# Moving the layer-norm statistics of one early token chunk from VectorE bn_stats to ScalarE accumulating activations

A Trainium2 kernel in raw Bass, reviewed for correctness before it was run.

## The reference

~~~python
import numpy as np
import jax
import jax.numpy as jnp
def _softmax(x, axis=-1):
    return jax.nn.softmax(x, axis=axis)
def _gelu(x):
    return jax.nn.gelu(x, approximate=True)
def _silu(x):
    return jax.nn.silu(x)
def _sigmoid(x):
    return jax.nn.sigmoid(x)
def _layernorm(x, axis=-1, eps=1e-05):
    m = jnp.mean(x, axis=axis, keepdims=True)
    v = jnp.var(x, axis=axis, keepdims=True)
    return (x - m) / jnp.sqrt(v + eps)
def _scatter_add(tgt, idx, src, axis=0):
    return tgt.at[idx].add(src)
def _segment_sum(src, seg, n):
    return jax.ops.segment_sum(src, seg, n)
kernel_name = 'mk_xattn_ffn_d1_seqx_r8_4775ad'
def setup_inputs(seed: int=0):
    np.random.seed(seed)
    _w = jnp.asarray
    def _rec_inputs():
        import jax
        import jax.numpy as jnp
        _rk = jax.random.key(seed)
        x = 0.0003765 + 1 * jax.random.normal(jax.random.fold_in(_rk, 1), (128, 64, 128), jnp.float32)
        _lenS = 64 - jax.random.randint(jax.random.fold_in(_rk, 7), (128,), 0, max(1, 64 // 4) + 1, jnp.int32)
        _lenS2 = 64 - jax.random.randint(jax.random.fold_in(_rk, 8), (128,), 0, max(1, 64 // 4) + 1, jnp.int32)
        _ctx_1024P = jax.random.normal(jax.random.fold_in(_rk, 11), (128, 16, 128), jnp.float32)
        _ctx_1024c = jax.random.dirichlet(jax.random.fold_in(_rk, 511), 0.3 * jnp.ones((16,), jnp.float32), (128, 64))
        _ctx_1024t = jnp.einsum('bsk,bkd->bsd', _ctx_1024c, _ctx_1024P)
        _ctx_1024t = _ctx_1024t * jax.lax.rsqrt(jnp.mean(jnp.square(_ctx_1024t)) + 1e-12) * 0.953939
        ctx_1024 = -0.000292821 + 1.00034 * (_ctx_1024t + 0.3 * jax.random.normal(jax.random.fold_in(_rk, 611), (128, 64, 128), jnp.float32))
        return (x, ctx_1024)
    x, ctx_1024 = _rec_inputs()
    def _L0_xattn_setup():
        import jax, jax.numpy as jnp
        import numpy as np
        NUM_HEADS = 16
        def _split_heads(x, num_heads):
            B, S, H = x.shape
            dh = H // num_heads
            return x.reshape(B, S, dh, num_heads).transpose(0, 3, 1, 2)
        key = jax.random.key(seed)
        ks = jax.random.split(key, 11)
        B, S, D, H = (2, 256, 128, 128)
        s = lambda k, shape, scale=1.0: jax.random.normal(k, shape, dtype=jnp.float32) * scale
        return {'KEY': s(ks[0], (B, S, D)), 'VALUE': s(ks[1], (B, S, D)), 'QUERY': s(ks[2], (B, S, D)), 'Wk_w': s(ks[3], (H, D), 0.02), 'Wk_b': s(ks[4], (H,), 0.02), 'Wq_w': s(ks[5], (H, D), 0.02), 'Wq_b': s(ks[6], (H,), 0.02), 'Wv_w': s(ks[7], (H, D), 0.02), 'Wv_b': s(ks[8], (H,), 0.02), 'Wo_w': s(ks[9], (H, H), 0.02), 'Wo_b': s(ks[10], (H,), 0.02)}
    _L0_xattn_all = _L0_xattn_setup()
    _L0_xattn_in = {k: v for k, v in _L0_xattn_all.items() if k in ('Wk_w', 'Wk_b', 'Wq_w', 'Wq_b', 'Wv_w', 'Wv_b', 'Wo_w', 'Wo_b')}
    del _L0_xattn_all
    def _L0_ffn_setup():
        import jax, jax.numpy as jnp
        import numpy as np
        GROUP = 16
        EPS = 1e-05
        def _dequant(q, scale):
            w = q.astype(jnp.float32) / 7.5 - 1.0
            return w * jnp.repeat(scale, GROUP, axis=1)
        def _qlora_linear(x, q, scale, bias, la, lb):
            w = _dequant(q, scale)
            base = jnp.einsum('btd,od->bto', x, w) + bias
            lora = jnp.einsum('btr,or->bto', jnp.einsum('btd,rd->btr', x, la), lb)
            return base + lora
        def _layernorm(x, g, b):
            mu = jnp.mean(x, axis=-1, keepdims=True)
            var = jnp.mean(jnp.square(x - mu), axis=-1, keepdims=True)
            return (x - mu) * jax.lax.rsqrt(var + EPS) * g + b
        key = jax.random.key(seed)
        ks = jax.random.split(key, 6)
        D, R, B, T = (128, 32, 8, 512)
        x = jax.random.normal(ks[0], (B, T, D), dtype=jnp.float32)
        qweights = jax.random.randint(ks[1], (6, D, D), 0, 16, dtype=jnp.int32)
        scales = jax.random.uniform(ks[2], (6, D, D // GROUP), dtype=jnp.float32)
        biases = jax.random.normal(ks[3], (6, D), dtype=jnp.float32) * 0.02
        lora_a = jax.random.normal(ks[4], (6, R, D), dtype=jnp.float32) * 0.02
        lora_b = jax.random.normal(ks[5], (6, D, R), dtype=jnp.float32) * 0.02
        ln_gamma = jnp.ones((3, D), dtype=jnp.float32)
        ln_beta = jnp.zeros((3, D), dtype=jnp.float32)
        return {'x': x, 'qweights': qweights, 'scales': scales, 'biases': biases, 'lora_a': lora_a, 'lora_b': lora_b, 'ln_gamma': ln_gamma, 'ln_beta': ln_beta}
    _L0_ffn_all = _L0_ffn_setup()
    _L0_ffn_in = {k: v for k, v in _L0_ffn_all.items() if k in ('qweights', 'scales', 'biases', 'lora_a', 'lora_b', 'ln_gamma', 'ln_beta')}
    del _L0_ffn_all
    return {'x': x, 'ctx_1024': ctx_1024, 'L0_xattn_Wk_w': _L0_xattn_in['Wk_w'], 'L0_xattn_Wk_b': _L0_xattn_in['Wk_b'], 'L0_xattn_Wq_w': _L0_xattn_in['Wq_w'], 'L0_xattn_Wq_b': _L0_xattn_in['Wq_b'], 'L0_xattn_Wv_w': _L0_xattn_in['Wv_w'], 'L0_xattn_Wv_b': _L0_xattn_in['Wv_b'], 'L0_xattn_Wo_w': _L0_xattn_in['Wo_w'], 'L0_xattn_Wo_b': _L0_xattn_in['Wo_b'], 'L0_ffn_qweights': _L0_ffn_in['qweights'], 'L0_ffn_scales': _L0_ffn_in['scales'], 'L0_ffn_biases': _L0_ffn_in['biases'], 'L0_ffn_lora_a': _L0_ffn_in['lora_a'], 'L0_ffn_lora_b': _L0_ffn_in['lora_b'], 'L0_ffn_ln_gamma': _L0_ffn_in['ln_gamma'], 'L0_ffn_ln_beta': _L0_ffn_in['ln_beta']}
def reference(x, ctx_1024, L0_xattn_Wk_w, L0_xattn_Wk_b, L0_xattn_Wq_w, L0_xattn_Wq_b, L0_xattn_Wv_w, L0_xattn_Wv_b, L0_xattn_Wo_w, L0_xattn_Wo_b, L0_ffn_qweights, L0_ffn_scales, L0_ffn_biases, L0_ffn_lora_a, L0_ffn_lora_b, L0_ffn_ln_gamma, L0_ffn_ln_beta):
    import jax
    import jax.numpy as jnp
    def _L0_xattn_ref(KEY, VALUE, QUERY, Wk_w, Wk_b, Wq_w, Wq_b, Wv_w, Wv_b, Wo_w, Wo_b):
        import jax, jax.numpy as jnp
        import numpy as np
        NUM_HEADS = 16
        def _split_heads(x, num_heads):
            B, S, H = x.shape
            dh = H // num_heads
            return x.reshape(B, S, dh, num_heads).transpose(0, 3, 1, 2)
        nh = NUM_HEADS
        k = _split_heads(KEY @ Wk_w.T + Wk_b, nh)
        q = _split_heads(QUERY @ Wq_w.T + Wq_b, nh)
        v = _split_heads(VALUE @ Wv_w.T + Wv_b, nh)
        dh = q.shape[-1]
        score = jnp.einsum('bhij,bhkj->bhik', k, q) / jnp.sqrt(jnp.asarray(dh, k.dtype))
        attn = jax.nn.softmax(score, axis=1)
        out = jnp.einsum('bhik,bhij->bhjk', attn, v)
        B = out.shape[0]
        out = out.transpose(0, 2, 1, 3).reshape(B, -1, out.shape[-1]).transpose(0, 2, 1)
        res = out @ Wo_w.T + Wo_b
        return res
    def _L0_ffn_ref(x, qweights, scales, biases, lora_a, lora_b, ln_gamma, ln_beta):
        import jax, jax.numpy as jnp
        import numpy as np
        GROUP = 16
        EPS = 1e-05
        def _dequant(q, scale):
            w = q.astype(jnp.float32) / 7.5 - 1.0
            return w * jnp.repeat(scale, GROUP, axis=1)
        def _qlora_linear(x, q, scale, bias, la, lb):
            w = _dequant(q, scale)
            base = jnp.einsum('btd,od->bto', x, w) + bias
            lora = jnp.einsum('btr,or->bto', jnp.einsum('btd,rd->btr', x, la), lb)
            return base + lora
        def _layernorm(x, g, b):
            mu = jnp.mean(x, axis=-1, keepdims=True)
            var = jnp.mean(jnp.square(x - mu), axis=-1, keepdims=True)
            return (x - mu) * jax.lax.rsqrt(var + EPS) * g + b
        h = x
        for blk in range(3):
            i0, i1 = (2 * blk, 2 * blk + 1)
            y = _qlora_linear(h, qweights[i0], scales[i0], biases[i0], lora_a[i0], lora_b[i0])
            y = _layernorm(y, ln_gamma[blk], ln_beta[blk])
            y = jax.nn.gelu(y, approximate=False)
            y = _qlora_linear(y, qweights[i1], scales[i1], biases[i1], lora_a[i1], lora_b[i1])
            h = y + h
        return h
    x = x + _L0_xattn_ref(ctx_1024, ctx_1024, _layernorm(x, axis=-1), L0_xattn_Wk_w, L0_xattn_Wk_b, L0_xattn_Wq_w, L0_xattn_Wq_b, L0_xattn_Wv_w, L0_xattn_Wv_b, L0_xattn_Wo_w, L0_xattn_Wo_b)
    x = x + _L0_ffn_ref(_layernorm(x, axis=-1), L0_ffn_qweights, L0_ffn_scales, L0_ffn_biases, L0_ffn_lora_a, L0_ffn_lora_b, L0_ffn_ln_gamma, L0_ffn_ln_beta)
    return x
_drawn_inputs = setup_inputs
def setup_inputs(seed=0):
    import zlib
    import numpy as np
    out = dict(_drawn_inputs(seed))
    spreads = {'L0_ffn_ln_gamma': (1.0, 0.2), 'L0_ffn_ln_beta': (0.0, 0.1)}
    factors = {'L0_xattn_Wk_w': 8.0,
     'L0_xattn_Wk_b': 8.0,
     'L0_xattn_Wq_w': 8.0,
     'L0_xattn_Wq_b': 8.0,
     'L0_xattn_Wv_b': 2.728,
     'L0_ffn_biases': 5.181,
     'L0_ffn_lora_a': 5.257,
     'L0_ffn_lora_b': 5.344}
    for name, (base, spread) in spreads.items():
        noise = np.random.default_rng([zlib.crc32(name.encode()), seed]).standard_normal(out[name].shape)
        drawn = base * np.exp(spread * noise) if base else spread * noise
        out[name] = jnp.asarray(drawn.astype(out[name].dtype))
    for name, factor in factors.items():
        out[name] = (out[name] * factor).astype(out[name].dtype)
    return out
~~~

## The kernel before

This version passed the check below.

Parts that the change does not touch are left out, as marked.

~~~python
from contextlib import ExitStack
import concourse.bass as bass
from concourse import mybir
F32 = mybir.dt.float32
F16 = mybir.dt.float16
BF16 = mybir.dt.bfloat16
I32 = mybir.dt.int32
ALU = mybir.AluOpType
ACT = mybir.ActivationFunctionType
AX_X = mybir.AxisListType.X
AX_XY = mybir.AxisListType.XY
BATCH, SEQ, D = 128, 64, 128
HEADS = 16
DH = D // HEADS
TOKENS = BATCH * SEQ
P = 128
TILE = P
CHUNK = 512
TPC = CHUNK // TILE
ADJ = 2
BANDS = HEADS // ADJ
NCHUNK = TOKENS // CHUNK
PPC = CHUNK // (2 * SEQ)
GROUPS = 4
SLOTS = HEADS // GROUPS
ROWS_PER_SLOT = DH * 2 * 2
GROUP = 16
NSC = D // GROUP
RANK = 32
NLIN = 6
NBLK = 3
EPS = 1e-5
SCALE = 1.0 / (DH ** 0.5)
STACK_DMAS = SLOTS + 2
ROW_BQ, ROW_BK, ROW_BV, ROW_BO = 0, 1, 2, 3
ROW_BL = 4
ROW_GAMMA = ROW_BL + NLIN
ROW_BETA = ROW_GAMMA + NBLK
NROWS = ROW_BETA + NBLK
BIAS_ROWS = [ROW_BV, ROW_BO, ROW_BL, ROW_BL + 2, ROW_BL + 4]
STAGES = 8
EARLY = {"PE": {1: (14, 1), 2: (15, 0)},
         "DVE": {2: (15, 1)},
         "ACT": {1: (14, 1), 2: (15, 2), 4: (16, 2)},
         "POOL": {2: (15, 1), 3: (16, 0), 4: (16, 2)}}
FIRST_STEP = 5
AHEAD = 3
X_STATS = {0: (12, 2), 1: (13, 1), 2: (14, 0)}
X_VARIANCES = {0: (12, 3), 1: (13, 2), 2: (14, 1)}
X_SCALES = {0: (13, 0), 1: (13, 3), 2: (14, 2)}
X_SCALED = [{0: (13, 3), 1: (14, 1), 2: (15, 0)}, {0: (14, 0), 1: (14, 2), 2: (15, 1)}]
def build(nc, x, ctx_in, wk, bk, wq, bq, wv, bv, wo, bo, qw, qs, qb, la, lb, gamma, beta, out):
    x_t = x.rearrange("b s d -> (b s) d").rearrange("(c t p) d -> c p t d", t=TPC, p=P)
    ctx_t = ctx_in.rearrange("b s d -> (b s) d").rearrange("(c t p) d -> c p t d", t=TPC, p=P)
    out_t = out.rearrange("b s d -> (b s) d").rearrange("(c t p) d -> c p t d", t=TPC, p=P)
    q_dram = nc.dram_tensor("q_parts", [NCHUNK, P, 2, 2 * CHUNK], F16, kind="Internal").ap()
    k_dram = nc.dram_tensor("k_parts", [NCHUNK, P, 2, CHUNK], F16, kind="Internal").ap()
    with ExitStack() as es:
        def sb(name, shape, dt=F32):
            return es.enter_context(nc.sbuf_tensor(name, shape, dt))
        def ps(name, shape, dt=F32):
            return es.enter_context(nc.psum_tensor(name, shape, dt))
        def sem(name):
            return es.enter_context(nc.semaphore(name))
        ident = sb("ident", [P, P])
        ident_bf = sb("ident_bf", [P, P], BF16)
        neg_ident = sb("neg_ident", [P, P], F16)
        minus_half = sb("minus_half", [P, 2 * TPC])
        w_in = {k: sb("w_in_" + k, [P, P]) for k in "qkvo"}
        rows = sb("rows", [NROWS, P])
        rows_h = sb("rows_h", [NROWS, P])
        qw_in = sb("qw_in", [P, NLIN, P], I32)
        qs_in = sb("qs_in", [P, NLIN, NSC])
        la_in = sb("la_in", [RANK, NLIN, D])
        lb_in = sb("lb_in", [P, NLIN, RANK])
        wq_sum = sb("wq_sum", [P, 1])
        wq_mean = sb("wq_mean", [P, 1])
        wq_c = sb("wq_c", [P, P])
        w_t = {k: sb("w_t_" + k, [P, P]) for k in "qkv"}
        wo_split = sb("wo_split", [P, 2, 2, P])
        wo_t = sb("wo_t", [P, 2, 2, P])
        cols = sb("cols", [P, NROWS])
        cols_h = sb("cols_h", [P, NROWS])
        row_mid = sb("row_mid", [NROWS, P], BF16)
        row_r1 = sb("row_r1", [NROWS, P])
        row_r2 = sb("row_r2", [NROWS, P])
        bias3 = sb("bias3", [P, P], BF16)
        bias3_h = sb("bias3_h", [P, P], BF16)
        pick = sb("pick", [P, NROWS], BF16)
        pick_a = sb("pick_a", [P, NROWS])
        pick_row = sb("pick_row", [P, len(BIAS_ROWS), P], BF16)
        w_deq = sb("w_deq", [P, NLIN, P])
        lb_t = sb("lb_t", [RANK, NLIN, P])
        lin_t = sb("lin_t", [P, NLIN, P])
        centre = sb("centre", [P, P])
        fold = sb("fold", [P, 3])
        la_mean = sb("la_mean", [RANK, 2])
        row_mean = sb("row_mean", [NROWS, 3])
        rows_c = sb("rows_c", [NROWS, P])
        neg_last = sb("neg_last", [P, P])
        one_col = sb("one_col", [P, 1])
        res_cols = sb("res_cols", [P, 2])
        seed = sb("seed", [P, 2, P])
        x_all = sb("x_all", [P, NCHUNK, TPC, D])
        ctx_sb = [sb(f"ctx_sb{i}", [P, TPC, D]) for i in range(2)]
        stats = sb("stats", [P, TPC, 6])
        agg = sb("agg", [P, 4, TPC])
        veps4 = sb("veps4", [P, TPC])
        half_rstd = sb("half_rstd", [P, TPC])
        xln = sb("xln", [P, TPC, D])
        xln_t = sb("xln_t", [P, CHUNK])
        ctx_tr = [sb(f"ctx_tr{i}", [P, CHUNK]) for i in range(2)]
        parts = [sb(f"parts{i}", [P, 2, 2, CHUNK], F16) for i in range(2)]
        k_stack = [sb(f"k_stack{i}", [P, GROUPS, CHUNK], F16) for i in range(2)]
        q_stack = [sb(f"q_stack{i}", [P, GROUPS, 2, CHUNK], F16) for i in range(2)]
        v_diag = [sb(f"v_diag{i}", [P, PPC * HEADS * 32]) for i in range(2)]
        negmax = [sb(f"negmax{i}", [P, SEQ], BF16) for i in range(2)]
        probs = [sb(f"probs{i}", [P, BANDS, SEQ, ADJ]) for i in range(4)]
        zsum = [sb(f"zsum{i}", [P, SEQ]) for i in range(2)]
        rz = [sb(f"rz{i}", [P, SEQ]) for i in range(4)]
        att_t = [sb(f"att_t{i}", [P, 2, CHUNK // 2]) for i in range(2)]
        st2 = [None] + [sb(f"st2_{v}", [P, 2 * TPC if v == 1 else TPC, 6]) for v in range(1, 4)]
        ag2 = [None] + [sb(f"ag2_{v}", [P, 4, 2 * TPC if v == 1 else TPC]) for v in range(1, 4)]
        ve2 = [None] + [sb(f"ve2_{v}", [P, 2 * TPC if v == 1 else TPC]) for v in range(1, 4)]
        nm2 = sb("nm2", [P, TPC])
        rs2 = [None] + [sb(f"rs2_{v}", [P, 2 * TPC if v == 1 else TPC]) for v in range(1, 4)]
        nmr2 = sb("nmr2", [P, TPC])
        x_rs = [sb(f"x_rs{i}", [P, TPC]) for i in range(2)]
        x_nmr = [sb(f"x_nmr{i}", [P, TPC]) for i in range(2)]
        z = [[sb(f"z{v}_{i}", [P, TPC, D]) for i in range(2 if v == 0 else 1)] for v in range(4)]
# ... lines 131 to 134 left out
        wo_ps = ps("wo_ps", [P, CHUNK])
        work0 = ps("work0", [P, CHUNK])
        work1 = ps("work1", [P, CHUNK])
        bank = [score_ps[0][:, 0:CHUNK], score_ps[0][:, CHUNK:], score_ps[1][:, 0:CHUNK], score_ps[1][:, CHUNK:],
                att_ps[:, :], wo_ps[:, :], work0[:, :], work1[:, :]]
        s_wk_load = sem("s_wk_load")
        s_wq_load = sem("s_wq_load")
        s_row_load = sem("s_row_load")
        s_vo_load = sem("s_vo_load")
        s_fload = sem("s_fload")
        s_const = sem("s_const")
        s_cast = sem("s_cast")
        s_wperm = sem("s_wperm")
        s_wq = sem("s_wq")
        s_zero = sem("s_zero")
        s_vzero = sem("s_vzero")
        s_var = sem("s_var")
        s_veps = sem("s_veps")
        s_split = sem("s_split")
        s_tr = sem("s_tr")
        s_wready = sem("s_wready")
        s_pick = sem("s_pick")
        s_deq = sem("s_deq")
        s_lbt_ps = sem("s_lbt_ps")
        s_lbt = sem("s_lbt")
        s_rows_c = sem("s_rows_c")
        s_res = sem("s_res")
        s_lint_ps = sem("s_lint_ps")
        s_lint = sem("s_lint")
        s_fold = sem("s_fold")
        s_neg_last = sem("s_neg_last")
        s_seed_ps = sem("s_seed_ps")
        s_seed = sem("s_seed")
        s_xin = [sem(f"s_xin{i}") for i in range(4)]
        s_xnext = [sem(f"s_xnext{i}") for i in range(2)]
        s_ctxin = [sem(f"s_ctxin{i}") for i in range(2)]
        s_aggr = sem("s_aggr")
        s_bn = sem("s_bn")
        s_rstd = sem("s_rstd")
        s_xln = sem("s_xln")
        s_xln_ps = sem("s_xln_ps")
        s_xln_t = sem("s_xln_t")
        s_ctx_ps = sem("s_ctx_ps")
        s_ctx_t = sem("s_ctx_t")
        s_q_ps, s_k_ps = sem("s_q_ps"), sem("s_k_ps")
        s_q_hi, s_k_hi = sem("s_q_hi"), sem("s_k_hi")
        s_q_rest, s_k_rest = sem("s_q_rest"), sem("s_k_rest")
        s_q_lo, s_k_lo = sem("s_q_lo"), sem("s_k_lo")
        s_q_out, s_k_out = sem("s_q_out"), sem("s_k_out")
        s_stack = [sem(f"s_stack{i}") for i in range(2)]
        h_xln, h_xln_ps, h_xln_t = sem("h_xln"), sem("h_xln_ps"), sem("h_xln_t")
        h_q_ps, h_q_hi, h_q_rest, h_q_lo = sem("h_q_ps"), sem("h_q_hi"), sem("h_q_rest"), sem("h_q_lo")
        h_stack, h_k_stack = sem("h_stack"), sem("h_k_stack")
        h_q_out = [sem(f"h_q_out{u}") for u in range(2)]
        s_v_ps = sem("s_v_ps")
        s_v = sem("s_v")
        s_att_t = sem("s_att_t")
        s_wo = sem("s_wo")
        s_x2 = sem("s_x2")
        s_scores = sem("s_scores")
        s_negmax = sem("s_negmax")
# ... lines 196 to 201 left out
        p_bn, p_mv, p_st, p_rs = ([None] + [sem(f"p_{w}{v}") for v in range(1, 4)] for w in ("bn", "mv", "st", "rs"))
        p_nmr = sem("p_nmr")
        p_xbn, p_xmv, p_xst, p_xrs = sem("p_xbn"), sem("p_xmv"), sem("p_xst"), sem("p_xrs")
        p_ysq = sem("p_ysq")
        p_z0 = sem("p_z0_scaled")
# ... lines 207 to 227 left out
        def early_steps(eng, c, p, step):
            if isinstance(c, int):
                for t, place in EARLY[eng].items():
                    if place == (c, p):
                        step(t, t % 2)
        def input_part(places, c, p, part):
            if isinstance(c, int):
                for t, place in places.items():
# ... lines 236 to 285 left out
        def _(sp):
# ... lines 287 to 316 left out
            def prologue():
                sp.dma_start(x_all[:, 0, :, :], x_t[0]).then_inc(s_xin[0], 16)
                sp.dma_start(w_in["k"][:, :], wk).then_inc(s_wk_load, 16)
                sp.dma_start(ctx_sb[0][:, :, :], ctx_t[0]).then_inc(s_ctxin[0], 16)
                sp.dma_start(w_in["q"][:, :], wq).then_inc(s_wq_load, 16)
                sp.dma_start(x_all[:, 1, :, :], x_t[1]).then_inc(s_xin[1], 16)
                sp.dma_start(ctx_sb[1][:, :, :], ctx_t[1]).then_inc(s_ctxin[1], 16)
                sp.dma_start(x_all[:, 2, :, :], x_t[2]).then_inc(s_xin[2], 16)
                for k, src in (("v", wv), ("o", wo)):
                    sp.dma_start(w_in[k][:, :], src).then_inc(s_vo_load, 16)
# ... lines 327 to 341 left out
                store_q(1, 1)
                sp.dma_start(x_all[:, 3, :, :], x_t[3]).then_inc(s_xin[3], 16)
                gather_k(1, 1)
                sp.wait_ge(s_const, 7)
# ... lines 346 to 348 left out
            def chunk(c, par, half):
                if live(c + 2):
                    store_q(c + 2, par)
                if live(c + 4):
                    sp.wait_ge(s_ctx_ps, c + 3)
                    sp.dma_start(ctx_sb[par][:, :, :], ctx_t[c + 4]).then_inc(s_ctxin[par], 16)
                    sp.dma_start(x_all[:, c + 4, :, :], x_t[c + 4]).then_inc(s_xnext[par], 16)
                if live(c + 2):
                    sp.wait_ge(s_scores, PPC * (c + 1))
# ... lines 358 to 360 left out
            def step(t, par):
                k = t - 7
                if live(k):
                    sp.wait_ge(p_out, k + 1)
                    sp.dma_start(out_t[k], x_all[:, k, :, :]).then_inc(s_store, 16)
            prologue()
            chunks(sp, chunk)
# ... lines 368 to 370 left out
            for u in range(2):
                sp.wait_ge(l_out, u + 1)
                sp.dma_start(out_t[NCHUNK - 1][:, 2 * u:2 * u + 2, :],
                             x_all[:, NCHUNK - 1, 2 * u:2 * u + 2, :]).then_inc(s_store, 16)
            sp.wait_ge(s_store, 16 * (NCHUNK + 1))
        @block.gpsimd
        def _(pool):
# ... lines 378 to 391 left out
            def input_variance(k):
# ... lines 393 to 397 left out
                nc.gpsimd.tensor_tensor(agg[:, 3, :], agg[:, 2, :], agg[:, 2, :], ALU.mult)
                nc.gpsimd.tensor_scalar(agg[:, 1, :], agg[:, 1, :], 4.0 / D, 4.0 * EPS, ALU.mult, ALU.add).then_inc(s_aggr, 1)
                pool.wait_ge(s_aggr, 3 * k - 7)
                nc.gpsimd.tensor_tensor(veps4[:, :], agg[:, 1, :], agg[:, 3, :], ALU.add).then_inc(s_aggr, 1)
# ... lines 402 to 418 left out
            def chunk(c, par, half):
                for p in range(PPC):
# ... lines 421 to 429 left out
                                                ALU.mult).then_inc(s_probs, 1)
                    if p == moments_slot(c) and live(c + 3):
                        input_variance(c + 3)
                    input_part(X_VARIANCES, c, p, input_variances)
                    input_part(X_SCALES, c, p, input_scales)
                    early_steps("POOL", c, p, step)
            def token_variance(lo, count, moments, mv, st_done):
                st, ag = st2[1][:, lo:lo + TPC, :], ag2[1][:, :, lo:lo + TPC]
                pool.wait_ge(moments, count)
                nc.gpsimd.tensor_tensor(ag[:, 1, :], st[:, :, 2], st[:, :, 5], ALU.add)
                if lo == 0:
                    nc.gpsimd.tensor_tensor(ag[:, 0, :], st[:, :, 1], st[:, :, 4], ALU.add)
                nc.gpsimd.tensor_tensor(ag[:, 2, :], st[:, :, 1], st[:, :, 4], ALU.subtract).then_inc(mv, 1)
                pool.wait_ge(mv, 2 * count - 1)
                if lo == 0:
                    nc.gpsimd.tensor_scalar(ag[:, 1, :], ag[:, 1, :], 4.0 / D, 4.0 * EPS, ALU.mult, ALU.add)
                    nc.gpsimd.tensor_scalar(nm2[:, :], ag[:, 0, :], -0.5, None, ALU.mult)
                    nc.gpsimd.tensor_tensor(ag[:, 3, :], ag[:, 2, :], ag[:, 2, :], ALU.mult).then_inc(mv, 1)
                else:
                    nc.gpsimd.tensor_scalar(ag[:, 1, :], ag[:, 1, :], 1.0 / D, EPS, ALU.mult, ALU.add)
                    nc.gpsimd.tensor_scalar(ag[:, 0, :], ag[:, 2, :], 0.25, None, ALU.mult).then_inc(mv, 1)
                    pool.wait_ge(mv, 2 * count)
                    nc.gpsimd.tensor_tensor(ag[:, 3, :], ag[:, 2, :], ag[:, 0, :], ALU.mult).then_inc(p_ysq, 1)
                    pool.wait_ge(p_ysq, 1)
                pool.wait_ge(mv, 2 * count)
                nc.gpsimd.tensor_tensor(ve2[1][:, lo:lo + TPC], ag[:, 1, :], ag[:, 3, :], ALU.add).then_inc(st_done, 1)
            def input_variances(t):
                if t > 0:
                    pool.wait_ge(p_nmr, t)
                token_variance(0, t + 1, p_xbn, p_xmv, p_xst)
            def input_scales(t):
                pool.wait_ge(p_xst, t + 1)
                if t > 1:
                    pool.wait_ge(p_z[0], t - 1)
                nc.gpsimd.tensor_tensor(x_rs[t % 2][:, :], ve2[1][:, 0:TPC], minus_half[:, 0:TPC],
                                        ALU.pow).then_inc(p_xrs, 1)
                pool.wait_ge(p_xrs, t + 1)
                nc.gpsimd.tensor_tensor(x_nmr[t % 2][:, :], nm2[:, :], x_rs[t % 2][:, :], ALU.mult).then_inc(p_nmr, 1)
            def norm_scales(v, lo, hi, count):
                pool.wait_ge(p_st[v], count)
                nc.gpsimd.tensor_tensor(rs2[v][:, lo:hi], ve2[v][:, lo:hi], minus_half[:, lo:hi],
                                        ALU.pow).then_inc(p_rs[v], 1)
            def step(t, par):
                for v, k in ((3, t - 6), (2, t - 4)):
                    if live(k):
                        if some(k):
                            pool.wait_ge(p_z[v], k)
                        norm_scales(v, 0, TPC, k + 1)
                if isinstance(t, int) and t == 2:
                    token_variance(TPC, 1, p_bn[1], p_mv[1], p_st[1])
                own = later(t)
                if own or live(t - 2):
                    if live(t - 3):
                        pool.wait_ge(p_z[1], t - 2)
                    norm_scales(1, 0 if own else TPC, 2 * TPC if live(t - 2) else TPC, t - 1)
                if own:
                    pool.wait_ge(p_rs[1], t - 1)
                    nc.gpsimd.tensor_tensor(nmr2[:, :], nm2[:, :], rs2[1][:, 0:TPC], ALU.mult).then_inc(p_nmr, 1)
                    if some(t - 1):
                        pool.wait_ge(p_zt[0], t - 1)
                    nc.gpsimd.tensor_tensor(z[0][par][:, :, :], x_all[:, t, :, :],
                                            rs2[1][:, 0:TPC].unsqueeze(2).broadcast_to([P, TPC, D]),
                                            ALU.mult).then_inc(p_z0, 1)
                    pool.wait_ge(p_nmr, t + 1)
                    pool.wait_ge(p_z0, t + 1 - AHEAD)
                    nc.gpsimd.tensor_tensor(z[0][par][:, :, :], z[0][par][:, :, :],
# ... lines 496 to 502 left out
            for u in range(2):
                pool.wait_ge(l_st, u + 1)
                nc.gpsimd.tensor_tensor(rs2[3][:, 2 * u:2 * u + 2], ve2[3][:, 2 * u:2 * u + 2],
                                        minus_half[:, 2 * u:2 * u + 2], ALU.pow).then_inc(l_rs, 1)
        @block.vector
        def _(dve):
            def input_stats_of(k):
                for t in range(TPC):
                    ins = nc.vector.bn_stats(stats[:, t, :], x_all[:, k, t, :])
                ins.then_inc(s_bn, 1)
            def first_variance(k):
# ... lines 514 to 642 left out
            def input_stats_ahead(t):
                dve.wait_ge(s_x2, t + 1)
                if t > 0:
                    dve.wait_ge(p_xmv, 2 * t - 1)
                input_stats(t).then_inc(p_xbn, 1)
            def combine_input(k, lo, hi):
# ... lines 649 to 656 left out
                if lo == 0:
                    dve.wait_ge(p_nmr, k)
                    nc.vector.tensor_scalar(nm2[:, :], ag[:, 0, 0:TPC], -0.5, None, ALU.mult)
                nc.vector.scalar_tensor_tensor(ag[:, 3, :], ag[:, 2, :], 0.25, ag[:, 2, :], ALU.mult,
# ... lines 661 to 679 left out
            def chunk(c, par, half):
                for p in range(PPC):
# ... lines 682 to 705 left out
                    if p == 3 and live(c - 2):
                        dve.wait_ge(s_wo, c - 1)
                        nc.vector.tensor_tensor(x_all[:, c - 2, :, :],
                                                wo_ps[:, :].rearrange("p (t d) -> p t d", t=TPC),
                                                x_all[:, c - 2, :, :], ALU.add).then_inc(s_x2, 1)
                    if isinstance(c, int) and (c, p) == (1, 0):
                        dve.wait_ge(s_res, 1)
# ... lines 713 to 728 left out
            def third_step():
                dve.wait_ge(s_x2, AHEAD + 1)
                dve.wait_ge(p_xrs, AHEAD)
                dve.wait_ge(p_rs[1], 1)
                input_stats(AHEAD)
# ... lines 734 to 742 left out
            def step_stats(t, par):
                if isinstance(t, int) and t <= FIRST_STEP:
                    dve.wait_ge(s_x2, t + 1 if t < FIRST_STEP else NCHUNK)
                if isinstance(t, int) and AHEAD <= t <= FIRST_STEP:
                    input_stats(t)
# ... lines 748 to 775 left out
            def last_steps():
# ... lines 777 to 810 left out
                for u in range(2):
                    dve.wait_ge(l_c[3], u + 1)
                    nc.vector.tensor_tensor(x_all[:, 15, 2 * u:2 * u + 2, :],
                                            by_token(bank[(4, 2)[u]])[:, 2 * u:2 * u + 2, :],
                                            x_all[:, 15, 2 * u:2 * u + 2, :], ALU.add).then_inc(l_out, 1)
            prologue()
            chunks(dve, chunk)
# ... lines 818 to 820 left out
        def _(act):
            def transposed(k, source, count):
                act.wait_ge(s_tr, count)
                nc.scalar.activation(w_t[k][:, :].rearrange("p (h j) -> p h j", j=DH),
                                     source[:, 0:P].rearrange("p (j h) -> p h j", j=DH), ACT.Copy).then_inc(s_wready, 1)
            def first_layer_seeds():
                act.wait_ge(s_seed_ps, 1)
                nc.scalar.activation(seed[:, :, :].rearrange("p v d -> p (v d)"), wo_ps[:, 2 * P:4 * P],
                                     ACT.Copy).then_inc(s_seed, 1)
            def transposed_layers(u):
                act.wait_ge(s_lint_ps, u + 1)
                lo, hi = 4 * u, min(4 * u + 4, NLIN)
                nc.scalar.activation(lin_t[:, lo:hi, :].rearrange("p l d -> p (l d)"),
                                     (att_ps, wo_ps)[u][:, 0:P * (hi - lo)], ACT.Copy).then_inc(s_lint, hi - lo)
            def normalised_input(k):
                act.wait_ge(s_rstd, k + 1)
# ... lines 837 to 841 left out
            def context_columns(k, par):
                act.wait_ge(s_ctx_ps, k + 1)
                if some(k - 1):
                    act.wait_ge(s_v_ps, k - 1)
                nc.scalar.activation(ctx_tr[par][:, :], work1[:, :], ACT.Copy).then_inc(s_ctx_t, 1)
            def input_columns(k):
                act.wait_ge(s_xln_ps, k + 1)
                if some(k):
                    act.wait_ge(s_q_ps, k)
                nc.scalar.activation(xln_t[:, :], work0[:, :], ACT.Copy).then_inc(s_xln_t, 1)
            def q_high(k, par):
                act.wait_ge(s_q_ps, k + 1)
# ... lines 854 to 858 left out
                nc.scalar.activation(parts[par][:, 0, 0, :], work0[:, :], ACT.Identity,
                                     bias=cols_h[:, ROW_BQ:ROW_BQ + 1]).then_inc(s_q_hi, 1)
            def q_low(k, par):
                act.wait_ge(s_q_rest, k + 1)
                nc.scalar.activation(parts[par][:, 0, 1, :], work0[:, :], ACT.Identity,
                                     bias=cols_h[:, ROW_BQ:ROW_BQ + 1]).then_inc(s_q_lo, 1)
            def k_high(k, par):
                act.wait_ge(s_k_ps, k + 1)
                if some(k - 1):
                    act.wait_ge(s_k_out, 16 * (k - 1))
                nc.scalar.activation(parts[par][:, 1, 0, :], work1[:, :], ACT.Identity,
                                     bias=cols_h[:, ROW_BK:ROW_BK + 1]).then_inc(s_k_hi, 1)
            def k_low(k, par):
                act.wait_ge(s_k_rest, k + 1)
                nc.scalar.activation(parts[par][:, 1, 1, :], work1[:, :], ACT.Identity,
                                     bias=cols_h[:, ROW_BK:ROW_BK + 1]).then_inc(s_k_lo, 1)
            def value_blocks(k, par, src=work0):
                for b in range(2):
# ... lines 877 to 887 left out
            def bias_columns():
                act.wait_ge(s_tr, 3)
                nc.scalar.activation(cols[:, :], bank[3][:, 0:NROWS], ACT.Copy).then_inc(s_wready, 1)
                nc.scalar.activation(cols_h[:, :], bank[3][:, NROWS:2 * NROWS], ACT.Copy).then_inc(s_wready, 1)
            def first_input(u, done):
                for t in (2 * u, 2 * u + 1):
                    ins = nc.scalar.activation(xln[:, t, :], x_all[:, 0, t, :], ACT.Copy, scale=half_rstd[:, t:t + 1])
                ins.then_inc(done, 1)
            def first_columns(u, src, ready, done):
                act.wait_ge(ready, 1)
                nc.scalar.activation(xln_t[:, half_columns(u)], src[:, half_columns(u)], ACT.Copy).then_inc(done, 1)
            def first_q_part(u, l, src, ready, done):
                act.wait_ge(ready, 1)
                nc.scalar.activation(parts[0][:, 0, l, half_columns(u)], src[:, half_columns(u)], ACT.Identity,
                                     bias=cols_h[:, ROW_BQ:ROW_BQ + 1]).then_inc(done, 1)
            def gather_first_k():
                act.wait_ge(s_k_out, 16)
# ... lines 905 to 907 left out
            def prologue():
# ... lines 909 to 917 left out
                act.wait_ge(s_wready, 4)
                nc.scalar.activation(neg_last[:, :], cols[:, ROW_BL + 5:ROW_BL + 6].broadcast_to([P, P]), ACT.Copy,
                                     scale=-1.0).then_inc(s_neg_last, 1)
                first_q_part(0, 0, wo_ps, h_q_ps, h_q_hi)
                first_columns(1, work0, s_xln_ps, s_xln_t)
# ... lines 923 to 932 left out
                nc.scalar.activation(wo_t[:, :, :, :].rearrange("p o b n -> p (o b n)"), bank[3],
                                     ACT.Copy).then_inc(s_wready, 1)
                q_high(1, 1)
                k_low(1, 1)
                q_low(1, 1)
                normalised_input(2)
            def chunk(c, par, half):
                def exponentials(p):
                    n = PPC * c + p
                    act.wait_ge(s_shifted, n + 1)
                    if some(n - 3):
                        act.wait_ge(s_pv, n - 3)
                    nc.scalar.activation(probs[p][:, :, :, :],
                                         score_ps[p % 2][:, :].rearrange("p (u s k) -> p u k s", s=ADJ, k=SEQ),
                                         ACT.Exp, scale=SCALE).then_inc(s_exp, 1)
                if live(c):
                    exponentials(0)
                if isinstance(c, int) and c == 0:
                    input_columns(2)
                    context_columns(2, 0)
                elif live(c + 2):
                    context_columns(c + 2, par)
                    input_columns(c + 2)
                if isinstance(c, int) and c == 1:
                    first_layer_seeds()
                for u in range(2):
                    input_part(X_SCALED[u], c, 0, lambda t, u=u: input_scaled(t, u))
                early_steps("ACT", c, 0, step)
                if live(c):
                    exponentials(1)
                if live(c + 2):
                    q_high(c + 2, par)
                    if isinstance(c, int) and c == 0:
                        transposed_layers(0)
                    q_low(c + 2, par)
                if isinstance(c, int) and c == 0:
                    act.wait_ge(s_v_ps, 1)
                    act.wait_ge(s_vzero, 2)
                    value_blocks(0, 0, wo_ps)
                for u in range(2):
                    input_part(X_SCALED[u], c, 1, lambda t, u=u: input_scaled(t, u))
                early_steps("ACT", c, 1, step)
                if live(c - 1):
                    act.wait_ge(s_pv, PPC * c)
                    if some(c - 2):
                        act.wait_ge(s_wo, c - 2)
                    nc.scalar.activation(att_t[1 - par][:, :, :].rearrange("p o t -> p (o t)"), att_ps[:, :],
                                         ACT.Copy).then_inc(s_att_t, 1)
                if isinstance(c, int) and c == NCHUNK:
                    normalise(1, 1, TPC, 2, first_layer_bank(1, 3, 1))
                if live(c):
                    exponentials(2)
                if live(c + 2):
                    k_high(c + 2, par)
                    if isinstance(c, int) and c == 0:
                        transposed_layers(1)
                    k_low(c + 2, par)
                for u in range(2):
                    input_part(X_SCALED[u], c, 2, lambda t, u=u: input_scaled(t, u))
                early_steps("ACT", c, 2, step)
                if live(c):
                    exponentials(3)
                if live(c + 3):
                    normalised_input(c + 3)
                if live(c + 1):
                    act.wait_ge(s_v_ps, c + 2)
                    if live(c - 1):
                        act.wait_ge(s_pv, PPC * c)
                    value_blocks(c + 1, 1 - par)
                for u in range(2):
                    input_part(X_SCALED[u], c, 3, lambda t, u=u: input_scaled(t, u))
                early_steps("ACT", c, 3, step)
                if isinstance(c, int) and c == NCHUNK - 1:
                    third_step()
            def input_scaled(t, u):
                act.wait_ge(p_nmr, t + 1)
                if t > 1:
                    act.wait_ge(p_zt[0], t - 1)
                for i in half_tiles(u):
                    ins = nc.scalar.activation(z[0][t % 2][:, i, :], x_all[:, t, i, :], ACT.Identity,
                                               bias=x_nmr[t % 2][:, i:i + 1], scale=x_rs[t % 2][:, i:i + 1])
                if u == 1:
                    ins.then_inc(p_z[0], 1)
            def normalise(v, k, lo, count, src):
                act.wait_ge(p_rs[v], count)
                if some(k):
                    act.wait_ge(p_zt[v], k)
                for t in range(TPC):
                    ins = nc.scalar.activation(z[v][0][:, t, :], src[:, TILE * t:TILE * (t + 1)], ACT.Copy,
                                               scale=rs2[v][:, lo + t:lo + t + 1])
                    if t == 1 and v == 2 and isinstance(k, int) and k == NCHUNK - 1:
                        ins.then_inc(l_z[2], 1)
                ins.then_inc(p_z[v], 1)
            def gelu(v, k, src):
                if live(k):
                    act.wait_ge(p_zt[v], k + 1)
                    if some(k):
                        act.wait_ge(p_c[v], k)
                    nc.scalar.activation(g[v - 1][:, :], src, ACT.Gelu,
                                         bias=cols[:, ROW_BETA + v - 1:ROW_BETA + v],
                                         scale=cols[:, ROW_GAMMA + v - 1:ROW_GAMMA + v]).then_inc(p_g[v], 1)
            def turned_input(k, i, src):
                act.wait_ge(p_zt[0], k + 1)
                if some(k - 1):
                    act.wait_ge(p_h[1], k - 1)
                nc.scalar.activation(h[0][i][:, :], src, ACT.Identity, bias=one_col[:, :],
                                     scale=1.0 if later(k) else 2.0).then_inc(p_h[0], 1)
            def third_step():
                gelu(1, 0, transpose_bank(1, 3, 1))
                act.wait_ge(s_seed, 1)
                act.wait_ge(s_exp, PPC * NCHUNK)
                nc.scalar.activation(by_token(bank[1]), seed_rows(2), ACT.Copy).then_inc(p_seed2, 1)
                turned_input(2, 0, turned_input_bank(3))
            def step(t, par):
# ... lines 1047 to 1051 left out
                if live(t - 5):
                    if live(t - 6):
                        act.wait_ge(p_z[3], t - 5)
                    nc.scalar.activation(by_token(bank[0]), seed_rows(3), ACT.Copy).then_inc(p_seed3, 1)
                if live(t - 4):
                    normalise(2, t - 4, 0, t - 3, bank[1])
                if live(t - 3):
                    act.wait_ge(p_z[2], t - 3)
                    nc.scalar.activation(by_token(bank[1]), seed_rows(2), ACT.Copy).then_inc(p_seed2, 1)
                if live(t - 1):
                    turned_input(t - 1, (par - 1) % 2, turned_input_bank(t))
                if live(t - 2):
                    normalise(1, t - 2, TPC, t - 1, first_layer_bank(1, t, par))
            def last_steps():
                def gelu(v, dst, src):
                    nc.scalar.activation(dst, src, ACT.Gelu, bias=cols[:, ROW_BETA + v - 1:ROW_BETA + v],
                                         scale=cols[:, ROW_GAMMA + v - 1:ROW_GAMMA + v]).then_inc(
                                             p_g[v] if dst.shape[1] == CHUNK else l_g[v], 1)
                def half_seed(u):
                    nc.scalar.activation(last_first_layer(u).rearrange("p (t d) -> p t d", t=2),
                                         seed[:, 1, :].unsqueeze(1).broadcast_to([P, 2, P]), ACT.Copy).then_inc(l_seed3, 1)
                act.wait_ge(p_z[2], 16)
                half_seed(0)
# ... lines 1075 to 1101 left out
        def _(pe):
# ... lines 1103 to 1270 left out
            def chunk(c, par, half):
                for p in range(PPC):
# ... lines 1273 to 1315 left out
                    if p == 3 and live(c - 1):
                        pe.wait_ge(s_att_t, c)
                        if some(c - 1):
                            pe.wait_ge(s_x2, c - 1)
                        else:
                            pe.wait_ge(s_seed, 1)
# ... lines 1322 to 1408 left out
            def step(t, par):
                if isinstance(t, int):
# ... lines 1411 to 1414 left out
                    elif t == FIRST_STEP:
                        pe.wait_ge(s_x2, NCHUNK)
                for v, k in ((3, t - 6), (2, t - 4), (1, t - 2)):
                    if v == 2 and live(t - 7):
# ... lines 1419 to 1525 left out
_INS = ["x", "ctx_1024", "L0_xattn_Wk_w", "L0_xattn_Wk_b", "L0_xattn_Wq_w", "L0_xattn_Wq_b", "L0_xattn_Wv_w",
        "L0_xattn_Wv_b", "L0_xattn_Wo_w", "L0_xattn_Wo_b", "L0_ffn_qweights", "L0_ffn_scales", "L0_ffn_biases",
        "L0_ffn_lora_a", "L0_ffn_lora_b", "L0_ffn_ln_gamma", "L0_ffn_ln_beta"]
def kernel(**inputs):
# ... lines 1530 to 1535 left out
    for name in _INS:
        a = _np.ascontiguousarray(inputs[name])
        arrays[f"in_{name}"] = a
        args.append(nc.dram_tensor(f"in_{name}", a.shape, _mybir.dt.from_np(a.dtype), kind="ExternalInput").ap())
    args.append(nc.dram_tensor("out_0", (BATCH, SEQ, D), F32, kind="ExternalOutput").ap())
# ... lines 1541 to 1544 left out
~~~

## The change

The change takes the input statistics of token chunk 2, needed before the feed-forward layers, off VectorE while the attention loop is still running. ScalarE makes two passes over the chunk. A scaled Copy accumulates the negated mean into `nm2`, and a Square biased by `nm2` accumulates the squared deviations into `x_sq`. GpSimd then forms the variance with one `tensor_scalar` and goes on to the same `input_scales` as before, with two new semaphores carrying the hand-offs.

~~~diff
--- before.py
+++ after.py
@@ -44,10 +44,12 @@
          "ACT": {1: (14, 1), 2: (15, 2), 4: (16, 2)},
          "POOL": {2: (15, 1), 3: (16, 0), 4: (16, 2)}}
 FIRST_STEP = 5
 AHEAD = 3
-X_STATS = {0: (12, 2), 1: (13, 1), 2: (14, 0)}
-X_VARIANCES = {0: (12, 3), 1: (13, 2), 2: (14, 1)}
+X_STATS = {0: (12, 2), 1: (13, 1)}
+X_SUMS = {2: (14, 0)}
+X_SQUARES = {2: (14, 1)}
+X_VARIANCES = {0: (12, 3), 1: (13, 2), 2: (14, 2)}
 X_SCALES = {0: (13, 0), 1: (13, 3), 2: (14, 2)}
 X_SCALED = [{0: (13, 3), 1: (14, 1), 2: (15, 0)}, {0: (14, 0), 1: (14, 2), 2: (15, 1)}]
 def build(nc, x, ctx_in, wk, bk, wq, bq, wv, bv, wo, bo, qw, qs, qb, la, lb, gamma, beta, out):
     x_t = x.rearrange("b s d -> (b s) d").rearrange("(c t p) d -> c p t d", t=TPC, p=P)
@@ -99,8 +101,10 @@
         rows_c = sb("rows_c", [NROWS, P])
         neg_last = sb("neg_last", [P, P])
         one_col = sb("one_col", [P, 1])
         res_cols = sb("res_cols", [P, 2])
+        x_sq = sb("x_sq", [P, TPC])
+        unused = sb("unused", [P, 2, TPC, D], BF16)
         seed = sb("seed", [P, 2, P])
         x_all = sb("x_all", [P, NCHUNK, TPC, D])
         ctx_sb = [sb(f"ctx_sb{i}", [P, TPC, D]) for i in range(2)]
         stats = sb("stats", [P, TPC, 6])
@@ -158,8 +162,9 @@
         s_lbt_ps = sem("s_lbt_ps")
         s_lbt = sem("s_lbt")
         s_rows_c = sem("s_rows_c")
         s_res = sem("s_res")
+        p_xsum, p_xsq = sem("p_xsum"), sem("p_xsq")
         s_lint_ps = sem("s_lint_ps")
         s_lint = sem("s_lint")
         s_fold = sem("s_fold")
         s_neg_last = sem("s_neg_last")
@@ -453,8 +458,13 @@
                     pool.wait_ge(p_ysq, 1)
                 pool.wait_ge(mv, 2 * count)
                 nc.gpsimd.tensor_tensor(ve2[1][:, lo:lo + TPC], ag[:, 1, :], ag[:, 3, :], ALU.add).then_inc(st_done, 1)
             def input_variances(t):
+                if t == 2:
+                    pool.wait_ge(p_xsq, 1)
+                    pool.wait_ge(p_xrs, 2)
+                    nc.gpsimd.tensor_scalar(ve2[1][:, 0:TPC], x_sq[:, :], 1.0 / D, EPS, ALU.mult, ALU.add).then_inc(p_xst, 1)
+                    return
                 if t > 0:
                     pool.wait_ge(p_nmr, t)
                 token_variance(0, t + 1, p_xbn, p_xmv, p_xst)
             def input_scales(t):
@@ -956,8 +966,9 @@
                 if isinstance(c, int) and c == 1:
                     first_layer_seeds()
                 for u in range(2):
                     input_part(X_SCALED[u], c, 0, lambda t, u=u: input_scaled(t, u))
+                input_part(X_SUMS, c, 0, input_sums)
                 early_steps("ACT", c, 0, step)
                 if live(c):
                     exponentials(1)
                 if live(c + 2):
@@ -970,8 +981,9 @@
                     act.wait_ge(s_vzero, 2)
                     value_blocks(0, 0, wo_ps)
                 for u in range(2):
                     input_part(X_SCALED[u], c, 1, lambda t, u=u: input_scaled(t, u))
+                input_part(X_SQUARES, c, 1, input_squares)
                 early_steps("ACT", c, 1, step)
                 if live(c - 1):
                     act.wait_ge(s_pv, PPC * c)
                     if some(c - 2):
@@ -1003,8 +1015,21 @@
                     input_part(X_SCALED[u], c, 3, lambda t, u=u: input_scaled(t, u))
                 early_steps("ACT", c, 3, step)
                 if isinstance(c, int) and c == NCHUNK - 1:
                     third_step()
+            def input_sums(t):
+                act.wait_ge(s_x2, t + 1)
+                act.wait_ge(p_nmr, t)
+                for i in range(TPC):
+                    ins = nc.scalar.activation(unused[:, 0, i, :], x_all[:, t, i, :], ACT.Copy, scale=-1.0 / D,
+                                               accum_out=nm2[:, i:i + 1])
+                ins.then_inc(p_xsum, 1)
+            def input_squares(t):
+                act.wait_ge(p_xsum, 1)
+                for i in range(TPC):
+                    ins = nc.scalar.activation(unused[:, 1, i, :], x_all[:, t, i, :], ACT.Square, bias=nm2[:, i:i + 1],
+                                               accum_out=x_sq[:, i:i + 1])
+                ins.then_inc(p_xsq, 1)
             def input_scaled(t, u):
                 act.wait_ge(p_nmr, t + 1)
                 if t > 1:
                     act.wait_ge(p_zt[0], t - 1)
~~~

## The check

The check is the build for the chip, then a run in the instruction-level simulator with its race detector on. The run must end, and the outputs must be finite and agree with the reference within bounds. The ways it can end:

A. it passes
B. a data race: two accesses to the same memory (SBUF, PSUM or DRAM) that nothing orders, a PSUM bank conflict among them
C. a semaphore race: a wait that different increments can meet, or an increment or clear that is not ordered with a wait and can change what the wait sees
D. deadlock or hang: instructions wait on each other for ever, whether the build finds the cycle, the simulator stops, or the run times out
E. NaN or inf turns up in an output or on the way
F. wrong values: finite, but they differ from the reference by more than the check allows
G. a read of memory that was never written or still holds another tile's data, or an access out of bounds
H. the build refuses the kernel: no space, an operand or instruction that the hardware rules do not allow, or a check of the builder such as low-precision accumulation
I. the chip stops the program with an error

## The review, before the run

**Scale of `ve2[1]` (least trusted).** Chunks 0 and 1 still go through `token_variance(0, ...)`.
- That path computes `ag[:, 1, :] * 4.0 / D + 4.0 * EPS` and adds the square of `ag[:, 2, :]`, the difference of the two half means.
- With S the sum of the two half M2 values, var = S/D + (m1-m2)²/4. So `ve2` holds 4(var+eps).
- `input_scales` raises it to `minus_half`, so `x_rs` is rstd/2, and `x_nmr` is -mean·rstd/2. `input_scaled` therefore writes half the layer norm into `z[0]`.
- `turned_input` undoes this with `scale=1.0 if later(k) else 2.0`.

The new branch for `t == 2` writes `x_sq * 1.0 / D + EPS`, which is var+eps without the factor 4. `x_rs[0]` is then the full rstd, and `z[0][0]` is the full layer norm.

The consumer is unchanged: `third_step` calls `turned_input(2, 0, ...)`. `later(2)` must be false, since otherwise GpSimd's `own` path would also fill z for chunk 2, which `input_scaled(2, u)` already fills. The previous version also needed the 2.0 for this chunk. The scale is therefore still 2.0, and `h[0]` receives twice the layer norm.

Example: var = 1 gave ve2 = 4, x_rs = 0.5, and 0.5·2 = 1. Now ve2 = 1, x_rs = 1, and 1·2 = 2.

The norm inside the first block mostly hides the doubling, but the residual `y + h` does not. About one extra unit of rms enters h for 512 of 8192 tokens and changes blocks 2 and 3. The result is finite and far beyond rounding.

**Accumulated values.** The Copy with scale -1/D sums to -mean, which matches the old `-0.5 * ag[:, 0]`. Square with bias `nm2` sums (x-mean)². Both accumulator destinations are F32, and only the discarded output is BF16. The ScalarE activation-table page of the Trainium skill says the accumulator adds the fp32 results along the free dimension. That fits, provided each instruction starts afresh.

**`nm2`.**
- Its last reader before the new write is `input_scales(1)`, which raises `p_nmr` to 2. `input_sums` waits `p_nmr, t` = 2.
- Square reads it after `p_xsum` 1.
- GpSimd reads it after `p_xsq` 1.
- The next VectorE write waits `p_nmr, k` = 3.

All of these are ordered.

**`x_sq` and `unused`.** `x_sq` has one write per column and is read after `p_xsq`. `unused` has separate halves and a separate slice per i, so no bytes are written twice. It costs 2 KiB per partition, and the listed buffers leave room.

**`ve2[1][:, 0:TPC]`.** The old value is read by `input_scales(1)`, which raises `p_xrs` to 2; the new branch waits `p_xrs, 2`. Its increment makes `p_xst` 3, which is what `input_scales(2)` needs.

**`x_all[:, 2]`.** `s_x2` ≥ 3 is reached at chunk 4, long before (14, 0).

**`st2[1]`.** VectorE overwrites it in `third_step` after `p_xrs` 3, which follows the last `token_variance(0, ...)`.

**Counts.** `p_xbn` now ends at 2 and `p_xmv` at 4. The only visible VectorE wait on `p_xmv` is `2 * t - 1`, now at most 1. A higher wait in an omitted line would hang, but `third_step` uses `p_xrs` for that purpose.

**Deadlock.**
- ScalarE at (14, 0) waits for GpSimd's (13, 3), which needs exponentials of chunk 13, issued earlier.
- GpSimd at (14, 2) waits for ScalarE's (14, 1).
- Within (14, 2), `X_VARIANCES` runs before `X_SCALES`.
- `p_z[0]` ≥ 1 comes from (14, 0).

No cycle is visible.

**Build.** Square and Copy with F32 accumulators look legal, and GpSimd's new operands are all SBUF.

Chances: A 2%, B 2%, C 1%, D 2%, E 1%, F 90%, G 0.5%, H 1%, I 0.5%.

Forecast: F

## The result

The version gave wrong values.

~~~text
output 0 (128, 64, 128): relative error 7.147e-02 (under 2e-2 is asked for); farthest at (21, 60, 96): -5.865474224090576 for 2.6737589836120605
~~~

## The repair

A later version passed the same check. Against the failing version:

~~~diff
--- before.py
+++ after.py
@@ -456,19 +456,19 @@
                     pool.wait_ge(mv, 2 * count)
                     nc.gpsimd.tensor_tensor(ag[:, 3, :], ag[:, 2, :], ag[:, 0, :], ALU.mult).then_inc(p_ysq, 1)
                     pool.wait_ge(p_ysq, 1)
                 pool.wait_ge(mv, 2 * count)
                 nc.gpsimd.tensor_tensor(ve2[1][:, lo:lo + TPC], ag[:, 1, :], ag[:, 3, :], ALU.add).then_inc(st_done, 1)
             def input_variances(t):
                 if t == 2:
                     pool.wait_ge(p_xsq, 1)
                     pool.wait_ge(p_xrs, 2)
-                    nc.gpsimd.tensor_scalar(ve2[1][:, 0:TPC], x_sq[:, :], 1.0 / D, EPS, ALU.mult, ALU.add).then_inc(p_xst, 1)
+                    nc.gpsimd.tensor_scalar(ve2[1][:, 0:TPC], x_sq[:, :], 4.0 / D, 4.0 * EPS, ALU.mult, ALU.add).then_inc(p_xst, 1)
                     return
                 if t > 0:
                     pool.wait_ge(p_nmr, t)
                 token_variance(0, t + 1, p_xbn, p_xmv, p_xst)
             def input_scales(t):
                 pool.wait_ge(p_xst, t + 1)
                 if t > 1:
                     pool.wait_ge(p_z[0], t - 1)
                 nc.gpsimd.tensor_tensor(x_rs[t % 2][:, :], ve2[1][:, 0:TPC], minus_half[:, 0:TPC],
~~~

## Why

**The fault.** The new branch of `input_variances` for `t == 2` writes `ve2[1]` at a different scale from the path it replaces: `nc.gpsimd.tensor_scalar(ve2[1][:, 0:TPC], x_sq[:, :], 1.0 / D, EPS, ALU.mult, ALU.add)`. `x_sq` holds the sum of (x - mean)² over the D columns, so this line yields var + eps.

The old path, `token_variance(0, ...)`, scales the sum of the two half M2 values by `4.0 / D`, adds `4.0 * EPS`, then adds the squared difference of the half means. With var = S/D + (m1 - m2)²/4, that is 4(var + eps).

**How it travels.** `input_scales` raises `ve2[1][:, 0:TPC]` to `minus_half`, an exponent of -1/2 by its name and by the buffer name `half_rstd`.
- From 4(var + eps) it gives `x_rs` = rstd/2.
- From var + eps it gives the full rstd.

`x_nmr` is `nm2` times `x_rs`, so it doubles as well. `input_scaled(2, u)` uses both as scale and bias, so `z[0][0]` becomes the full layer norm instead of half of it. `third_step` then calls `turned_input(2, 0, turned_input_bank(3))`, whose scale is `1.0 if later(k) else 2.0`. The change did not touch that line, and the 2.0 now puts twice the layer norm into `h[0]`; the bias `one_col` added in the same line is not scaled. With var near 1: before, ve2 = 4, x_rs = 0.5, times 2 is 1; now ve2 = 1, x_rs = 1, times 2 is 2.

In the reference, the block norm removes most of a scale factor from its own branch, but `h = y + h` carries the doubled h into the later blocks.

**The tool's message.** The farthest element is (21, 60, 96). Its token is 21·64 + 60 = 1404. With `CHUNK = 512` that is chunk 2, tokens 1024 to 1535, the only chunk the new branch serves. If the relative error is a ratio of norms over the whole output and the chunks have similar norms, an error confined to one chunk in sixteen gives 7.147e-02 · 4, about 0.29 inside the chunk. That is plausible for a doubled residual input, but the definition of the error is not printed.

**The repair.** One line changes: `1.0 / D, EPS` becomes `4.0 / D, 4.0 * EPS`. `ve2[1]` is again 4(var + eps), `x_rs` is rstd/2, and the 2.0 in `turned_input` restores the norm. It is a cure, not a silencing: the convention shared by producer and consumer is met, and the check passes with all else unchanged. The factor 4 on EPS keeps eps at its reference weight. As far as this check in the simulator goes, the same run clears the ordering and the accumulating activations, since `input_sums`, `input_squares`, the waits and the new buffers stay as they were.

**Not settled.** The definition of `later` and the initial value of `minus_half` are in omitted lines. The repair fits a factor of 2 at that point but does not print either. Repairing the consumer instead, with a scale of 1.0 for chunk 2, would follow from the same arithmetic if no omitted line reads `z[0]` at the halved scale; it is not run.

## On a chip

Yes: the two immediates of the `tensor_scalar` are wrong whatever the timing, so a chip would silently produce a doubled first-block input for chunk 2. This rests on the code's arithmetic; no chip run is shown.

## The review in hindsight

The review was right, and for the reason that the repair confirms. The deciding step was to work out what the neighbouring path stores, "So `ve2` holds 4(var+eps)", and then to follow the new value to the unchanged consumer: "`third_step` calls `turned_input(2, 0, ...)`", with its scale of 2.0. The numeric example, 0.5·2 against 1·2, is exactly the factor that the repair takes out. The prediction that 512 of 8192 tokens are affected agrees with the farthest element lying in chunk 2.

`later(2)` being false was argued from the code, not read from a definition: GpSimd's `own` path would otherwise fill z for the same chunk. The repair fits that inference, though the definition is not printed. The semaphore and buffer traces found no fault, and the repaired version passed with those lines unchanged.

## What to carry to other kernels

When one producer of a shared buffer is replaced for some trips only, work out the exact scale that the old producer stored, constant factors included, and compare it with the new one. Then follow the value to the last unchanged consumer: a factor such as the 2.0 in `turned_input` may be there to undo it. A formula that matches the textbook, here var + eps, can still break the kernel's own convention. When a check names the farthest element, turn its index into a chunk number to see which path served it.
